# A change to a kernel

A Trainium2 kernel in raw Bass. Each change is traced through the code before it is run; then its result is given, and at the end why.

## The inputs

From the reference program:

~~~python
kernel_name = 'mk_adj_preln_d1_adj_256_28811c'
_drawn_inputs = setup_inputs
def setup_inputs(seed: int = 0):
    np.random.seed(seed)
    _w = jnp.asarray
    def _rec_inputs():
        import jax
        import jax.numpy as jnp
        _gk = jax.random.key(seed)
        x = -0.0005207 + 1.001 * jax.random.normal(jax.random.fold_in(_gk, 1), (8192, 256), jnp.float32)
        _w = (1.0 + jnp.arange(8192, dtype=jnp.float32)) ** -0.5
        _w = _w / _w.mean()
        _pij = jnp.clip(0.000488281 * _w[:, None] * _w[None, :], 0.0, 1.0)
        _a = jax.random.uniform(jax.random.fold_in(_gk, 2), (8192, 8192)) < _pij
        adj = _a.astype(jnp.int32)
        return x, adj
    x, adj = _rec_inputs()
    def _L0_gnn_setup():
        import jax, jax.numpy as jnp
        import numpy as np
        N, IN_DIM, OUT_DIM = (8192, 256, 256)
        NEG_INF = -1000000000.0
        key = jax.random.key(seed)
        k1, k2, k3, k4 = jax.random.split(key, 4)
        X = jax.random.normal(k1, (N, IN_DIM), dtype=jnp.float32)
        A = jax.random.randint(k2, (N, N), 0, 2).astype(jnp.int32)
        W_fc = jax.random.normal(k3, (IN_DIM, OUT_DIM), dtype=jnp.float32) * (1.0 / np.sqrt(IN_DIM))
        b_fc = jnp.zeros((OUT_DIM,), dtype=jnp.float32)
        w_att = jax.random.normal(k4, (2 * OUT_DIM,), dtype=jnp.float32) * (1.0 / np.sqrt(2 * OUT_DIM))
        b_att = jnp.zeros((), dtype=jnp.float32)
        return {'X': X, 'A': A, 'W_fc': W_fc, 'b_fc': b_fc, 'w_att': w_att, 'b_att': b_att}
    _L0_gnn_all = _L0_gnn_setup()
    _L0_gnn_in = {k: v for k, v in _L0_gnn_all.items() if k in ('W_fc', 'b_fc', 'w_att', 'b_att', )}
    del _L0_gnn_all
    return {
        "x": x,
        "adj": adj,
        "L0_gnn_W_fc": _L0_gnn_in["W_fc"],
        "L0_gnn_b_fc": _L0_gnn_in["b_fc"],
        "L0_gnn_w_att": _L0_gnn_in["w_att"],
        "L0_gnn_b_att": _L0_gnn_in["b_att"],
    }
def setup_inputs(seed=0):
    import zlib
    import numpy as np
    out = dict(_drawn_inputs(seed))
    spreads = {'L0_gnn_b_fc': (0.0, 0.1)}
    factors = {}
    for name, (base, spread) in spreads.items():
        noise = np.random.default_rng([zlib.crc32(name.encode()), seed]).standard_normal(out[name].shape)
        drawn = base * np.exp(spread * noise) if base else spread * noise
        out[name] = jnp.asarray(drawn.astype(out[name].dtype))
    for name, factor in factors.items():
        out[name] = (out[name] * factor).astype(out[name].dtype)
    return out
~~~

## The kernel

This version passes the check below. Parts that the changes do not touch are left out, as marked.

~~~python
from contextlib import ExitStack
import concourse.bass as bass
from concourse import mybir
ALU = mybir.AluOpType
ACT = mybir.ActivationFunctionType
AX = mybir.AxisListType
F32, F16, I32 = mybir.dt.float32, mybir.dt.float16, mybir.dt.int32
F8, BF16 = mybir.dt.float8e4, mybir.dt.bfloat16
P = 128
N = 8192
D = 256
NT = N // P
KH = D // P
LN_EPS = 1e-5
NV = D + 1
NE = D + 2
PITCH = 264
HIGH = PITCH
GT = 4
NG = NT // GT
DC = GT // 2
Q = 4
QP = P // Q
F = P // QP
CW = N // Q
PACK = 4
CWORDS = CW // PACK
PAIRS = NT // 2
QUARTER_ORDER = (0, 2, 1, 3)
RAW_TILES = 4
RAW = RAW_TILES * F
AHEAD = 6
# ... lines 33 to 40 stand in the diff
TOP = 32768.0
TINY = 1e-20
RSTD_STEPS = 5
EPI_STEPS = 7
NEG_INF = -1e9
MAX_SPREAD = 6.0
MAX_DEPTH = 1e8
MIN_G, MAX_G = 1e-12, 1e15
GEN_STEPS = 7
def build(nc, x, adj, w_fc, b_fc, w_att, b_att, scratch, out):
    with ExitStack() as ctx:
        def sb(name, shape, dt=F32):
            return ctx.enter_context(nc.sbuf_tensor(name, shape, dt))
        def sem(name):
            return ctx.enter_context(nc.semaphore(name))
        g_mem = sb("g_mem", [P, SHIFT + NT, PITCH])
        raw = sb("raw", [P, RAW, CW], BF16)
# ... lines 58 to 70 stand in the diff
        g_part = sb("g_part", [P, GT, D])
        ident = sb("ident", [P, P])
        ones_n = sb("ones_n", [P, P])
        eps = sb("eps", [P, 1])
        w_norm_sq = sb("w_norm_sq", [P, 1])
        w_norm = sb("w_norm", [P, 1])
        g_bound = sb("g_bound", [P, 1])
        inv_bound = sb("inv_bound", [P, 1])
# ... lines 79 to 85 stand in the diff
        direct = sb("direct", [P, 1], I32)
        neg_m = sb("neg_m", [P, 1])
        s_dst = sb("s_dst", [P, NT])
        e = sb("e", [P, NT])
        es = sb("es", [P, NT])
        den = sb("den", [P, 1])
        rden = sb("rden", [P, 1])
        lonely = sb("lonely", [P, 1])
        e_sums = sb("e_sums", [P, 2])
        late = sb("late", [P, 3 * GT, D])
        g_ext = g_mem[:, SHIFT:]
        slots = g_mem[:].rearrange("p t c -> p (t c)").bitcast(F16).rearrange("p (t c) -> p t c", c=2 * PITCH)
        low, high = slots[:, :, 0:D], slots[:, :, HIGH:HIGH + D]
        high_e = slots[:, :, HIGH:HIGH + D + 2]
# ... lines 100 to 108 stand in the diff
        base = late[:, 9]
        g_sum, g_mean = late[:, 10], late[:, 11]
        w_work = turned[:, RING - 1].rearrange("p t f b -> p (t f b)").bitcast(F32).rearrange("p (j k d) -> p j k d", j=4, k=KH)
        w_prod, w_sq = w_work[:, 0:2], w_work[:, 2]
        gen_adj = raw[:, 0:2 * F].rearrange("p f c -> p (f c)").bitcast(I32)
        gen_edge = gen_adj.bitcast(F32)
        gen_scores = raw[:, 2 * F:RAW].rearrange("p f c -> p (f c)").bitcast(F32)
        gen_blocks = gen_scores.rearrange("p (a t) -> p t a", t=NT)
        gen_s_dst = turned[:].rearrange("p h t f b -> p (h t f b)").bitcast(F32)
        gen_turned = y_t[:, :, 0:P]
        row_max, neg_row_max = den, lonely
        acc = ctx.enter_context(nc.psum_tensor("acc", [P, RING, 512], F32))
# ... lines 121 to 128 stand in the diff
        ident_ready = sem("ident_ready")
        consts = sem("consts")
        w_ready = sem("w_ready")
        w_sq_ready = sem("w_sq_ready")
        norms_psum = sem("norms_psum")
        norm_max = sem("norm_max")
        norm_root = sem("norm_root")
        bound_step = sem("bound_step")
        stats_done = sem("stats_done")
        var_ready = sem("var_ready")
        std_ready = sem("std_ready")
        rstd_step = sem("rstd_step")
        neg_mean_ready = sem("neg_mean_ready")
        y_dve = sem("y_dve")
        y_act = sem("y_act")
        yt_psum = sem("yt_psum")
        yt_ready = sem("yt_ready")
        g_psum = sem("g_psum")
        g_ready = sem("g_ready")
        part_sum = sem("part_sum")
        g_sum_ready = sem("g_sum_ready")
# ... lines 150 to 155 stand in the diff
        e_ready = sem("e_ready")
# ... lines 157 to 164 stand in the diff
        epi_step = sem("epi_step")
        out_ready = sem("out_ready")
        shift_step = sem("shift_step")
        check_step = sem("check_step")
        gen_setup = sem("gen_setup")
        gen_scratch = sem("gen_scratch")
        gen_s_dst_in = sem("gen_s_dst_in")
        gen_adj_in = sem("gen_adj_in")
        gen_x_in = sem("gen_x_in")
# ... lines 174 to 181 left out
        x_groups = x.rearrange("(p g n) d -> g p n d", p=P, n=GT)
        x_tiles = x.rearrange("(i p) d -> i p d", p=P)
        out_tiles = out.rearrange("(i p) d -> i p d", p=P)
        adj_quarters = adj.rearrange("(i f b) (q c) -> i q b f c", f=F, b=QP, q=Q)
# ... lines 186 to 188 left out
        def load_tile(i, slot):
            for q in QUARTER_ORDER:
                nc.gpsimd.dma_start(raw[q * QP:(q + 1) * QP, F * slot:F * (slot + 1)], adj_quarters[i, q]).then_inc(raw_in[slot], 16)
        def wait(eng, s, count):
            if not isinstance(count, int) or count > 0:
                eng.wait_ge(s, count)
        def is_direct(eng):
            eng.wait_ge(check_step, 6)
            return eng.value_load(direct[0:1, 0:1], min_val=0, max_val=1)
# ... lines 198 to 213 stand in the diff
            def store(i, slot):
                sp.wait_ge(out_ready, i + 1)
                sp.dma_start(out_tiles[i], y_out[:, slot]).then_inc(stored[slot], 16)
            def direct_rows():
                for i in range(RING):
                    load_residual(i, i)
                with sp.Fori(0, NT // RING - 1) as w:
                    for n in range(RING):
                        store(RING * w + n, n)
# ... lines 223 to 225 left out
                for slot in range(RING):
                    sp.wait_ge(stored[slot], 16 * (NT // RING))
            def general_rows():
                sp.wait_ge(s_dst_kept, 1)
                sp.dma_start(scratch.rearrange("(p t) -> p t", t=NT), s_dst[:]).then_inc(gen_scratch, 16)
                sp.wait_ge(gen_scratch, 16)
                sp.wait_ge(transposed, FIRST_ROWS * F)
                sp.dma_start(gen_s_dst, scratch.partition_broadcast(P)).then_inc(gen_s_dst_in, 16)
                for slot in range(RAW_TILES):
                    sp.wait_ge(raw_in[slot], 16 * Q * (1 + (slot < AHEAD - RAW_TILES)))
                def row_tile(w):
                    wait(sp, gen_step, GEN_STEPS * (w - 1) + 4)
                    sp.dma_start(gen_adj, adj_rows[w]).then_inc(gen_adj_in, 16)
                    wait(sp, gen_out, w)
                    sp.dma_start(x_res[:, 0], x_rows[w]).then_inc(gen_x_in, 16)
                    sp.wait_ge(gen_out, w + 1)
                    sp.dma_start(out_rows[w], y_out[:, 0]).then_inc(gen_stored, 16)
                row_tile(0)
                with sp.Fori(1, NT) as w:
                    row_tile(w)
                sp.wait_ge(gen_stored, 16 * NT)
            with sp.If(is_direct(sp) > 0):
                direct_rows()
            with sp.Else():
# ... lines 250 to 293 stand in the diff
                    for n in range(RAW_TILES):
                        next_tile(RAW_TILES * w + n, n)
        @block.tensor
# ... lines 297 to 324 stand in the diff
            pe.wait_ge(w_ready, 1)
            two_groups(0)
            pe.wait_ge(w_sq_ready, 1)
            pe.wait_ge(consts, 2)
            for k in range(KH):
                mm = nc.tensor.matmul(side_acc[:, 0, 0:D], ones_n[:], w_sq[:, k], start=(k == 0), stop=(k == KH - 1))
            mm.then_inc(norms_psum, 1)
# ... lines 332 to 337 stand in the diff
                    return nc.tensor.matmul(acc[:, bank, 0:D], turned_t, low[:, t], start=False, stop=False)
                def high_product():
                    return nc.tensor.matmul(acc[:, bank, 0:D + 2], turned_t, high_e[:, t], start=(t == 0), stop=(t == NT - 1))
                if t == 0:
                    high_product()
                    return low_product()
                low_product()
                return high_product()
# ... lines 346 to 354 stand in the diff
                        for t in range(first, end):
                            mm = products(row, row, t)
                        if end == NT:
                            mm.then_inc(summed, 1)
                    if end == NT - LAST_PIECE:
                        pe.wait_ge(g_sum_ready, 1)
                        nc.tensor.matmul(side_acc[:, 1, 0:D], ones_n[:], g_sum, start=True, stop=True).then_inc(g_mean_psum, 1)
                def row_tile(i, bank, slot):
                    pe.wait_ge(transposed, F * (i + 1))
                    wait(pe, out_ready, i - RING + 1)
                    pe.nop(nofuse=True)
                    for t in range(NT):
                        mm = products(bank, slot, t)
                    mm.then_inc(summed, 1)
                for i in range(FIRST_ROWS, RING):
                    row_tile(i, i, i)
                with pe.Fori(1, NT // RING) as w:
                    for n in range(RING):
                        row_tile(RING * w + n, n, n)
            def general_products():
                pe.wait_ge(g_ready, NT)
                pe.wait_ge(gen_setup, 2)
                def row_tile(w):
                    pe.wait_ge(gen_exp, w + 1)
                    wait(pe, gen_out, w)
                    for t in range(NT + 1):
                        if t < NT:
                            wait(pe, gen_turn_ready, NT * w + t - 1)
                            nc.tensor.transpose(turn_acc[:, t % 2, 0:P], gen_blocks[:, t], ident[:]).then_inc(gen_turn_psum, 1)
                        if t > 0:
                            pe.wait_ge(gen_turn_ready, NT * w + t)
                            nc.tensor.matmul(acc[:, 0, 0:NV], gen_turned[:, (t - 1) % 2], g_ext[:, t - 1, 0:NV],
                                             start=(t == 1), stop=(t == NT)).then_inc(gen_product, 1)
                row_tile(0)
                with pe.Fori(1, NT) as w:
                    row_tile(w)
            with pe.If(is_direct(pe) > 0):
                direct_products()
            with pe.Else():
                general_products()
        @block.scalar
# ... lines 396 to 435 stand in the diff
                    group(w, k)
            for k in range(2):
# ... lines 438 to 474 stand in the diff
                    nc.scalar.activation(gen_scores, gen_scores, ACT.Exp, bias=neg_row_max[:, 0:1]).then_inc(gen_exp, 1)
                    for t in range(NT):
                        act.wait_ge(gen_turn_psum, NT * w + t + 1)
                        wait(act, gen_product, NT * w + t - 1)
                        nc.scalar.activation(gen_turned[:, t % 2], turn_acc[:, t % 2, 0:P], ACT.Copy).then_inc(gen_turn_ready, 1)
                row_tile(0)
                with act.Fori(1, NT) as w:
                    row_tile(w)
            with act.If(is_direct(act) > 0):
                direct_parts()
            with act.Else():
                general_exponentials()
        @block.vector
# ... lines 488 to 501 stand in the diff
                    nc.vector.reciprocal(group_rstd, std[:, GT * g:GT * (g + 1)]).then_inc(rstd_step, 1)
# ... lines 503 to 540 stand in the diff
                                                              in1=wa_b[:, half * D:(half + 1) * D],
                                                              scale=1.0, scalar=0.0, op0=ALU.mult, op1=ALU.add,
                                                              accum_out=w_ext[:, k, D + j:D + j + 1])
                last.then_inc(w_ready, 1)
            def squares():
# ... lines 546 to 551 stand in the diff
                                                   accum_out=shift_terms[:, 1 + j:2 + j]).then_inc(shift_step, 1)
                dve.wait_ge(shift_step, 2)
                nc.vector.tensor_reduce(row_shift[:], shift_terms[:], AX.X, ALU.add).then_inc(shift_step, 1)
            def largest_norm():
                dve.wait_ge(norms_psum, 1)
                nc.vector.tensor_reduce(w_norm_sq[:], side_acc[:, 0, 0:D], AX.X, ALU.max).then_inc(norm_max, 1)
            def bound():
                dve.wait_ge(norm_root, 1)
                nc.vector.tensor_scalar(g_bound[:], w_norm[:], TINY, None, ALU.max).then_inc(bound_step, 1)
# ... lines 561 to 563 left out
                nc.vector.tensor_scalar(e_scale[:], inv_bound[:], TOP, None, ALU.mult).then_inc(bound_step, 1)
            def make_mask(i, f, slot, use):
                dve.wait_ge(raw_in[slot], 16 * Q * use)
                wait(dve, transposed, F * (i - 1) + f + 1)
                dve.nop(nofuse=True)
                nc.vector.tensor_scalar(mask[:, f], raw[:, F * slot + f], 0.0, None, ALU.is_gt, saturate=False).then_inc(masked, 1)
            def transpose_mask(i, slot, f):
                dve.wait_ge(masked, F * i + f + 1)
                wait(dve, summed, i - RING + 1)
                nc.vector.transpose(turned[:, slot, :, f], words[:, f]).then_inc(transposed, 1)
            def first_masks(j):
                i, f = j // (2 * F), j % F
                if j // F % 2 == 0:
# ... lines 577 to 606 stand in the diff
            nc.vector.tensor_scalar(spread, extremes_all[:, 0:1], extremes_all[:, 1:2], MAX_SPREAD, ALU.add, ALU.is_le).then_inc(check_step, 1)
            dve.wait_ge(bound_step, 3)
            dve.wait_ge(e_ready, 1)
            nc.vector.tensor_scalar(es[:], e[:], e_scale[:, 0:1], None, ALU.mult).then_inc(es_ready, 1)
            nc.vector.tensor_scalar(e_high, e[:], TOP, None, ALU.mult).then_inc(es_ready, 1)
            dve.wait_ge(es_ready, 2)
            nc.vector.scalar_tensor_tensor(e_low, e[:], TOP, e_high, ALU.mult, ALU.subtract).then_inc(es_ready, 1)
            dve.wait_ge(shift_step, 3)
            nc.vector.scalar_tensor_tensor(depth, extremes_all[:, 1:2], extremes_all[:, 2:3], row_shift[:],
                                           ALU.add, ALU.subtract).then_inc(check_step, 1)
# ... lines 617 to 621 left out
            nc.vector.tensor_reduce(direct[:], checks[:], AX.X, ALU.min).then_inc(check_step, 1)
            def low_part(t):
                dve.wait_ge(hi_ready, t + 1)
                nc.vector.scalar_tensor_tensor(low[:, t], g_ext[:, t, 0:D], es[:, bass.ds(t, 1)], high[:, t],
                                               ALU.mult, ALU.subtract).then_inc(lo_dve, 1)
            def epilogue(w, n):
                i = RING * w + n
                dve.wait_ge(x_res_in[n], 16 * (w + 1))
                nc.vector.tensor_tensor(shifted, x_res[:, n], b_all[:], ALU.add).then_inc(epi_step, 1)
                dve.wait_ge(summed, i + 1)
                nc.vector.tensor_copy(e_sums[:], acc[:, n, D:NE]).then_inc(epi_step, 1)
                dve.wait_ge(epi_step, EPI_STEPS * i + 2)
                nc.vector.tensor_scalar(lonely[:], e_sums[:, 0:1], 0.0, None, ALU.is_equal).then_inc(epi_step, 1)
                nc.vector.tensor_scalar(den[:], e_sums[:, 0:1], e_sums[:, 1:2], TINY, ALU.add, ALU.max).then_inc(epi_step, 1)
                dve.wait_ge(epi_step, EPI_STEPS * i + 4)
                nc.vector.tensor_scalar(den[:], den[:], inv_bound[:, 0:1], None, ALU.mult).then_inc(epi_step, 1)
                dve.wait_ge(epi_step, EPI_STEPS * i + 5)
                nc.vector.reciprocal(rden[:], den[:]).then_inc(epi_step, 1)
                nc.vector.scalar_tensor_tensor(base, g_mean, lonely[:, 0:1], shifted, ALU.mult, ALU.add).then_inc(epi_step, 1)
                dve.wait_ge(epi_step, EPI_STEPS * i + 7)
                wait(dve, stored[n], 16 * w)
                nc.vector.scalar_tensor_tensor(y_out[:, n], acc[:, n, 0:D], rden[:, 0:1], base,
                                               ALU.mult, ALU.add).then_inc(out_ready, 1)
            def ring(w):
                for n in range(RING):
                    i = RING * w + n
                    for f in range(F):
                        make_mask(i, f, n, w + 1)
                    epilogue(w - 1, n)
                    for f in range(F):
# ... lines 652 to 674 stand in the diff
                for n in range(RING):
# ... lines 676 to 683 stand in the diff
                def row_tile(w):
                    dve.wait_ge(gen_adj_in, 16 * (w + 1))
                    nc.vector.tensor_scalar(gen_edge, gen_adj, 0.0, None, ALU.is_gt).then_inc(gen_step, 1)
                    dve.wait_ge(gen_step, GEN_STEPS * w + 1)
                    wait(dve, gen_product, NT * w)
                    nc.vector.scalar_tensor_tensor(gen_scores, gen_s_dst, e[:, bass.ds(w, 1)], gen_edge,
                                                   ALU.add, ALU.mult).then_inc(gen_step, 1)
                    dve.wait_ge(gen_step, GEN_STEPS * w + 2)
                    nc.vector.tensor_scalar(gen_edge, gen_edge, 1.0, -NEG_INF, ALU.subtract, ALU.mult).then_inc(gen_step, 1)
                    dve.wait_ge(gen_step, GEN_STEPS * w + 3)
                    nc.vector.tensor_tensor(gen_scores, gen_scores, gen_edge, ALU.add).then_inc(gen_step, 1)
                    dve.wait_ge(gen_step, GEN_STEPS * w + 4)
                    nc.vector.tensor_reduce(row_max[:], gen_scores, AX.X, ALU.max).then_inc(gen_step, 1)
                    dve.wait_ge(gen_step, GEN_STEPS * w + 5)
                    nc.vector.tensor_scalar(neg_row_max[:], row_max[:], -1.0, None, ALU.mult).then_inc(gen_step, 1)
                    dve.wait_ge(gen_x_in, 16 * (w + 1))
                    nc.vector.tensor_tensor(shifted, x_res[:, 0], b_all[:], ALU.add).then_inc(gen_step, 1)
# ... lines 701 to 704 left out
                    wait(dve, gen_stored, 16 * w)
                    nc.vector.scalar_tensor_tensor(y_out[:, 0], acc[:, 0, 0:D], rden[:, 0:1], shifted,
                                                   ALU.mult, ALU.add).then_inc(gen_out, 1)
                row_tile(0)
                with dve.Fori(1, NT) as w:
# ... lines 710 to 715 left out
def kernel(**inputs):
# ... lines 717 to 727 left out
    args.append(nc.dram_tensor("scratch", (N,), F32, kind="Internal").ap())
    args.append(nc.dram_tensor("out", (N, D), F32, kind="ExternalOutput").ap())
# ... lines 730 to 732 left out
~~~

## The check

Each version is built for the chip and then run in the instruction-level simulator with its race detector on. The run must end, and the outputs must be finite and agree with the reference within bounds. A version can fail by a data race, a semaphore race, a deadlock, NaN or inf, wrong values, a read of memory that it has not written, or a refusal by the build. The simulator fills memory that was never written with NaN and refuses most reads of bytes that still belong to an earlier tile.

## Change 1, to the kernel above

~~~diff
--- before.py
+++ after.py
@@ -33,8 +33,9 @@
 RING = 4
 UNROLL = 8
 FIRST_ROWS = 3
-POOL_PART = 2
-DVE_PARTS = [0, 1, 3]
+PAIRS_G = GT // 2
+STATS_AFTER = {0: (1,), 1: (2,), 2: (3,), 3: (4, 5), 4: (6,), 5: (7, 8), 6: (9,), 7: (10,), 9: (11,), 11: (12,), 12: (13,), 13: (14,), 14: (15,)}
+EARLY_STEPS = [0] * 7 + [2, 3, 2, 3, 1, 1, 1, 1, 3]
 LAST_PIECE = 12
 PIECES = [(0, 2), (2, 4)] + [(t, t + 4) for t in range(4, NT - LAST_PIECE, 4)] + [(NT - LAST_PIECE, NT)]
 SHIFT = 8
@@ -58,13 +59,13 @@
         mask = sb("mask", [P, F, CW], F8)
         turned = sb("turned", [P, RING, CWORDS // QP, F, QP], I32)
         stats = sb("stats", [P, GT, 6])
-        mean_var = sb("mean_var", [P, 2, GT, 2])
-        neg_mean = sb("neg_mean", [P, 2, GT - DC])
+        mean_var = sb("mean_var", [P, NG, GT, 2])
+        neg_mean = sb("neg_mean", [P, NG, GT - DC])
         std = sb("std", [P, NT])
         rstd = sb("rstd", [P, NT])
         var_eps = sb("var_eps", [P, GT])
         newton = sb("newton", [P, GT])
-        y_t = sb("y_t", [P, 2, NE])
+        y_t = sb("y_t", [P, 2, 2 * D])
         w_ext = sb("w_ext", [P, KH, NE])
         wa_b = sb("wa_b", [P, 2 * D])
         b_all = sb("b_all", [P, D])
@@ -79,7 +80,8 @@
         e_scale = sb("e_scale", [P, 1])
         extremes = sb("extremes", [P, 3])
         least = sb("least", [P, 2])
-        extremes_all = sb("extremes_all", [P, 3])
+        max_row = sb("max_row", [3, 1])
+        max_diag = sb("max_diag", [3, 3])
         shift_terms = sb("shift_terms", [P, 3])
         row_shift = sb("row_shift", [P, 1])
         checks = sb("checks", [P, 4])
@@ -100,9 +102,6 @@
         e_high, e_low = slots[:, 0:NT, HIGH + D], slots[:, 0:NT, HIGH + D + 1]
         words = mask[:].rearrange("p f c -> p (f c)").bitcast(I32).rearrange("p (f a t) -> p f t a", f=F, a=QP)
         at = turned[:].rearrange("p h t f b -> p (h t f b)").bitcast(F8).rearrange("p (h t m r) -> p h t m r", h=RING, m=P, r=PACK)
-        x_in = [g_mem[:, GT * k:GT * (k + 1)].rearrange("p t c -> p (t c)")[:, 0:GT * D].rearrange("p (n d) -> p n d", n=GT)
-                for k in range(2)]
-        scaled = y_t[:, :, 0:D]
         y = late[:, 0:2 * GT].rearrange("p (k n) d -> p k n d", k=2)
         x_res, y_out = late[:, 0:RING], late[:, RING:2 * RING]
         shifted = late[:, 8]
@@ -121,8 +120,11 @@
         turn_acc = ctx.enter_context(nc.psum_tensor("turn_acc", [P, 2, 512], F32))
         side_acc = ctx.enter_context(nc.psum_tensor("side_acc", [P, 2, 512], F32))
         g_acc = acc
+        extremes_all = side_acc[:, 1, D:D + 3]
         weights_in = sem("weights_in")
-        x_in_s = [[sem(f"x_in_{k}_{who}") for who in ("dve", "act")] for k in range(2)]
+        biases_in = sem("biases_in")
+        x_in = [sem(f"x_in_{g}") for g in range(NG)]
+        x_first_in = sem("x_first_in")
         raw_in = [sem(f"raw_in_{k}") for k in range(RAW_TILES)]
         x_res_in = [sem(f"x_res_in_{k}") for k in range(RING)]
         stored = [sem(f"stored_{k}") for k in range(RING)]
@@ -150,6 +152,8 @@
         g_mean_psum = sem("g_mean_psum")
         g_mean_ready = sem("g_mean_ready")
         extremes_ready = sem("extremes_ready")
+        extremes_turned = sem("extremes_turned")
+        max_step = sem("max_step")
         extremes_all_ready = sem("extremes_all_ready")
         neg_m_ready = sem("neg_m_ready")
         s_dst_kept = sem("s_dst_kept")
@@ -157,8 +161,6 @@
         es_ready = sem("es_ready")
         hi_ready = sem("hi_ready")
         lo_dve = sem("lo_dve")
-        scaled_ready = sem("scaled_ready")
-        lo_pool = sem("lo_pool")
         masked = sem("masked")
         transposed = sem("transposed")
         summed = sem("summed")
@@ -198,16 +200,10 @@
         block = ctx.enter_context(nc.Block())
         @block.sync
         def _(sp):
-            def load_x(w):
-                for k in range(2):
-                    wait(sp, y_dve, DC * (2 * w + k - 1))
-                    sp.dma_start(x_in[k][:, 0:DC], x_groups[2 * w + k][:, 0:DC]).then_inc(x_in_s[k][0], 16)
-                    wait(sp, y_act, (GT - DC) * (2 * w + k - 1))
-                    sp.dma_start(x_in[k][:, DC:GT], x_groups[2 * w + k][:, DC:GT]).then_inc(x_in_s[k][1], 16)
-            for w in range(2):
-                load_x(w)
-            with sp.Fori(2, NG // 2) as w:
-                load_x(w)
+            sp.dma_start(g_ext[:, 0:DC, 0:D], x_groups[0][:, 0:DC]).then_inc(x_first_in, 16)
+            sp.dma_start(g_ext[:, DC:GT, 0:D], x_groups[0][:, DC:GT]).then_inc(x_in[0], 16)
+            for g in range(1, NG):
+                sp.dma_start(g_ext[:, GT * g:GT * (g + 1), 0:D], x_groups[g]).then_inc(x_in[g], 16)
             def load_residual(i, slot):
                 wait(sp, out_ready, i - RING + 1)
                 sp.dma_start(x_res[:, slot], x_tiles[i]).then_inc(x_res_in[slot], 16)
@@ -250,44 +246,37 @@
                 general_rows()
         @block.gpsimd
         def _(pool):
-            for i in range(RAW_TILES):
-                load_tile(i, i)
             nc.gpsimd.memset(ident[:], 0.0).then_inc(ident_ready, 1)
             pool.wait_ge(ident_ready, 1)
             nc.gpsimd.affine_select(out=ident[:], in_=ident[:], compare_op=ALU.not_equal, fill=1.0, base=0,
                                     pattern=[[-1, P]], channel_multiplier=1).then_inc(ident_ready, 1)
+            pool.wait_ge(x_in[NG - 1], 16)
+            for i in range(RAW_TILES):
+                load_tile(i, i)
             pool.wait_ge(g_ready, GT)
             nc.gpsimd.tensor_copy(g_part[:], g_ext[:, 0:GT, 0:D]).then_inc(part_sum, 1)
             def add_group(g):
                 pool.wait_ge(g_ready, GT * (g + 1))
                 pool.wait_ge(part_sum, g)
                 nc.gpsimd.tensor_tensor(g_part[:], g_part[:], g_ext[:, bass.ds(g * GT, GT), 0:D], ALU.add).then_inc(part_sum, 1)
-            with pool.Fori(1, NG - 1) as g:
+            with pool.Fori(1, 7) as g:
                 add_group(g)
-            pool.wait_ge(extremes_ready, 3)
-            nc.gpsimd.partition_all_reduce(extremes_all[:], extremes[:], P, bass.bass_isa.ReduceOp.max).then_inc(extremes_all_ready, 1)
-            add_group(NG - 1)
-            def low_parts(w):
-                for half in range(2):
-                    g = 2 * w + half
-                    t = 4 * g + POOL_PART
-                    pool.wait_ge(hi_ready, t + 1)
-                    wait(pool, lo_pool, g - 1)
-                    nc.gpsimd.tensor_tensor(scaled[:, half], g_ext[:, t, 0:D], es[:, bass.ds(t, 1)].to_broadcast([P, D]),
-                                            ALU.mult).then_inc(scaled_ready, 1)
-                    pool.wait_ge(scaled_ready, g + 1)
-                    nc.gpsimd.tensor_tensor(low[:, t], scaled[:, half], high[:, t],
-                                            ALU.subtract).then_inc(lo_pool, 1)
-            low_parts(0)
-            for i in range(RAW_TILES, AHEAD):
-                pool.wait_ge(masked, F * (i - RAW_TILES + 1))
-                load_tile(i, i % RAW_TILES)
+            pool.wait_ge(masked, F)
+            load_tile(RAW_TILES, 0)
+            with pool.Fori(7, 12) as g:
+                add_group(g)
+            pool.wait_ge(masked, 2 * F)
+            load_tile(RAW_TILES + 1, 1)
+            with pool.Fori(12, NG) as g:
+                add_group(g)
+            pool.wait_ge(part_sum, NG)
+            nc.gpsimd.tensor_tensor(g_part[:, 0:2], g_part[:, 0:2], g_part[:, 2:4], ALU.add).then_inc(part_sum, 1)
+            pool.wait_ge(part_sum, NG + 1)
+            nc.gpsimd.tensor_tensor(g_sum, g_part[:, 0], g_part[:, 1], ALU.add).then_inc(g_sum_ready, 1)
             def next_tile(i, slot):
                 pool.wait_ge(masked, F * (i - RAW_TILES + 1))
                 load_tile(i, slot)
             with pool.If(is_direct(pool) > 0):
-                with pool.Fori(1, NT // UNROLL) as w:
-                    low_parts(w)
                 for i in range(AHEAD, 2 * RAW_TILES):
                     next_tile(i, i % RAW_TILES)
                 with pool.Fori(2, NT // RAW_TILES) as w:
@@ -297,28 +286,31 @@
         def _(pe):
             pe.wait_ge(ident_ready, 2)
             def turn(w, m):
-                t = 2 * GT * w + m
-                g, n = 2 * w + m // GT, m % GT
-                if n < DC:
-                    pe.wait_ge(y_dve, DC * g + n + 1)
+                q = 2 * PAIRS_G * w + m
+                g, k = 2 * w + m // PAIRS_G, m // PAIRS_G % 2
+                if m % PAIRS_G == 0:
+                    pe.wait_ge(y_dve, DC * (g + 1))
                 else:
-                    pe.wait_ge(y_act, (GT - DC) * g + n - DC + 1)
-                wait(pe, yt_ready, t - 1)
-                for k in range(KH):
-                    mm = nc.tensor.transpose(turn_acc[:, m % 2, k * P:(k + 1) * P],
-                                             y[:, m // GT % 2, m % GT, k * P:(k + 1) * P], ident[:])
+                    pe.wait_ge(y_act, (GT - DC) * (g + 1))
+                wait(pe, yt_ready, q - 1)
+                for n in range(2):
+                    for h in range(KH):
+                        mm = nc.tensor.transpose(turn_acc[:, m % 2, n * D + h * P:n * D + (h + 1) * P],
+                                                 y[:, k, m % PAIRS_G * 2 + n, h * P:(h + 1) * P], ident[:])
                 mm.then_inc(yt_psum, 1)
             def times_w(w, m):
-                t = 2 * GT * w + m
-                pe.wait_ge(yt_ready, t + 1)
-                wait(pe, g_ready, t - GT + 1)
-                for k in range(KH):
-                    mm = nc.tensor.matmul(g_acc[:, m % GT, 0:NE], y_t[:, m % 2, k * P:(k + 1) * P], w_ext[:, k],
-                                          start=(k == 0), stop=(k == KH - 1))
-                mm.then_inc(g_psum, 1)
+                q = 2 * PAIRS_G * w + m
+                pe.wait_ge(yt_ready, q + 1)
+                for n in range(2):
+                    t = 2 * q + n
+                    wait(pe, g_ready, t - GT + 1)
+                    for h in range(KH):
+                        mm = nc.tensor.matmul(g_acc[:, (2 * m + n) % GT, 0:NE], y_t[:, m % 2, n * D + h * P:n * D + (h + 1) * P], w_ext[:, h],
+                                              start=(h == 0), stop=(h == KH - 1))
+                    mm.then_inc(g_psum, 1)
             def two_groups(w, last=False):
-                for m in range(2 * GT):
-                    if not (last and m == 2 * GT - 1):
+                for m in range(2 * PAIRS_G):
+                    if not (last and m == 2 * PAIRS_G - 1):
                         turn(w, m + 1)
                     times_w(w, m)
             turn(0, 0)
@@ -332,6 +324,10 @@
             with pe.Fori(1, NG // 2 - 1) as w:
                 two_groups(w)
             two_groups(NG // 2 - 1, last=True)
+            pe.wait_ge(extremes_ready, 3)
+            nc.tensor.transpose(side_acc[0:3, 0, 0:P], extremes[:], ident[:]).then_inc(extremes_turned, 1)
+            pe.wait_ge(max_step, 2)
+            nc.tensor.matmul(extremes_all, ones_n[0:3, :], max_diag[:], start=True, stop=True).then_inc(extremes_all_ready, 1)
             def products(bank, slot, t):
                 turned_t = at[:, slot, t // PACK, :, t % PACK]
                 def low_product():
@@ -346,9 +342,7 @@
             def direct_products():
                 pe.wait_ge(es_ready, 3)
                 for first, end in PIECES:
-                    from_pool = sum(t % 4 == POOL_PART for t in range(end))
-                    pe.wait_ge(lo_dve, end - from_pool)
-                    wait(pe, lo_pool, from_pool)
+                    pe.wait_ge(lo_dve, end)
                     for row in range(FIRST_ROWS):
                         if first == 0:
                             pe.wait_ge(transposed, F * (row + 1))
@@ -396,40 +390,49 @@
         def _(act):
             act.dma_start(w_ext[:, :, 0:D], w_fc.rearrange("(k p) d -> p k d", p=P)).then_inc(weights_in, 16)
             act.dma_start(wa_b[:], w_att.partition_broadcast(P)).then_inc(weights_in, 16)
-            act.dma_start(b_all[:], b_fc.partition_broadcast(P)).then_inc(weights_in, 16)
-            act.dma_start(shift_terms[:, 0:1], b_att.partition_broadcast(P)).then_inc(weights_in, 16)
+            act.dma_start(b_all[:], b_fc.partition_broadcast(P)).then_inc(biases_in, 16)
+            act.dma_start(shift_terms[:, 0:1], b_att.partition_broadcast(P)).then_inc(biases_in, 16)
             act.wait_ge(consts, 2)
-            def deviation(w, k):
-                g = 2 * w + k
+            def deviation(g):
                 act.wait_ge(var_ready, GT * (g + 1))
-                nc.scalar.activation(std[:, bass.ds(GT * g, GT)], mean_var[:, k, :, 1], ACT.Sqrt, bias=eps[:, 0:1]).then_inc(std_ready, 1)
-            def centre(w, k, n):
-                g = 2 * w + k
+                nc.scalar.activation(std[:, bass.ds(GT * g, GT)], mean_var[:, bass.ds(g, 1), :, 1], ACT.Sqrt, bias=eps[:, 0:1]).then_inc(std_ready, 1)
+            def centre(g, k, n):
                 act.wait_ge(neg_mean_ready, g + 1)
-                wait(act, yt_psum, GT * (g - 1))
-                nc.scalar.activation(y[:, k, n], x_in[k][:, n], ACT.Relu, bias=neg_mean[:, k, n - DC:n - DC + 1]).then_inc(y_act, 1)
-            def turned_y(t, slot):
-                act.wait_ge(yt_psum, t + 1)
-                wait(act, g_psum, t - 1)
-                nc.scalar.activation(y_t[:, slot, 0:D], turn_acc[:, slot, 0:D], ACT.Copy).then_inc(yt_ready, 1)
+                wait(act, yt_psum, PAIRS_G * (g - 1))
+                nc.scalar.activation(y[:, k, n], g_ext[:, bass.ds(GT * g + n, 1), 0:D], ACT.Relu,
+                                     bias=neg_mean[:, bass.ds(g, 1), n - DC:n - DC + 1]).then_inc(y_act, 1)
+            def turned_y(q, slot):
+                act.wait_ge(yt_psum, q + 1)
+                wait(act, g_psum, 2 * (q - 1))
+                nc.scalar.activation(y_t[:, slot], turn_acc[:, slot], ACT.Copy).then_inc(yt_ready, 1)
             def scaled_g(g, n):
                 act.wait_ge(g_psum, GT * g + n + 1)
                 act.wait_ge(rstd_step, RSTD_STEPS * (g + 1))
                 nc.scalar.activation(g_ext[:, GT * g + n, 0:NE], g_acc[:, n, 0:NE], ACT.Copy, scale=rstd[:, bass.ds(GT * g + n, 1)]).then_inc(g_ready, 1)
             def group(w, k, last=False):
                 g = 2 * w + k
-                for n in range(GT):
-                    turned_y(GT * g + n, n % 2)
-                    if not isinstance(g, int) or g > 0:
-                        scaled_g(g - 1, n)
-                    if n == 0 and not last:
-                        deviation(w + k, 1 - k)
-                    if 1 <= n <= GT - DC and not last:
-                        centre(w + k, 1 - k, DC + n - 1)
-            deviation(0, 0)
-            for n in range(DC, GT):
-                centre(0, 0, n)
-            group(0, 0)
+                turned_y(PAIRS_G * g, 0)
+                if not last:
+                    deviation(g + 1)
+                scaled_g(g - 1, 2)
+                scaled_g(g - 1, 3)
+                if not last:
+                    centre(g + 1, 1 - k, 2)
+                turned_y(PAIRS_G * g + 1, 1)
+                scaled_g(g, 0)
+                scaled_g(g, 1)
+                if not last:
+                    centre(g + 1, 1 - k, 3)
+            deviation(0)
+            centre(0, 0, 2)
+            centre(0, 0, 3)
+            turned_y(0, 0)
+            turned_y(1, 1)
+            deviation(1)
+            centre(1, 1, 2)
+            centre(1, 1, 3)
+            scaled_g(0, 0)
+            scaled_g(0, 1)
             group(0, 1)
             with act.Fori(1, 3) as w:
                 for k in range(2):
@@ -438,37 +441,30 @@
                 group(3, k)
             act.wait_ge(norm_max, 1)
             nc.scalar.activation(w_norm[:], w_norm_sq[:], ACT.Sqrt, scale=float(D * N)).then_inc(norm_root, 1)
-            with act.Fori(4, 6) as w:
-                for k in range(2):
-                    group(w, k)
-            with act.Fori(6, NG // 2 - 1) as w:
+            with act.Fori(4, NG // 2 - 1) as w:
                 for k in range(2):
                     group(w, k)
             group(NG // 2 - 1, 0)
             group(NG // 2 - 1, 1, last=True)
-            for n in range(GT):
+            for n in range(2, GT):
                 scaled_g(NG - 1, n)
             act.preload_act_table(ACT.Exp)
             act.wait_ge(neg_m_ready, 1)
             nc.scalar.activation(e[:], g_ext[:, :, D], ACT.Exp, bias=neg_m[:, 0:1]).then_inc(e_ready, 1)
             def high_part(w, n):
                 t = UNROLL * w + n
-                before = UNROLL // 4 * w + (n - SHIFT) // 4
-                if n % 4 == POOL_PART:
-                    wait(act, lo_pool, before + 1)
-                else:
-                    wait(act, lo_dve, 3 * before + DVE_PARTS.index(n % 4) + 1)
+                wait(act, lo_dve, t - SHIFT + 1)
                 nc.scalar.activation(high[:, t], g_ext[:, t, 0:D], ACT.Copy, scale=es[:, bass.ds(t, 1)]).then_inc(hi_ready, 1)
             act.wait_ge(es_ready, 1)
             for n in range(SHIFT):
                 high_part(0, n)
             def direct_parts():
-                with act.Fori(1, NT // UNROLL - 1) as w:
+                with act.Fori(1, NT // UNROLL) as w:
+                    act.wait_ge(part_sum, 2 * w)
                     for n in range(UNROLL):
                         high_part(w, n)
-                act.wait_ge(part_sum, NG)
-                for n in range(UNROLL):
-                    high_part(NT // UNROLL - 1, n)
+                act.wait_ge(g_mean_psum, 1)
+                nc.scalar.activation(g_mean, side_acc[:, 1, 0:D], ACT.Copy).then_inc(g_mean_ready, 1)
             def general_exponentials():
                 def row_tile(w):
                     act.wait_ge(gen_step, GEN_STEPS * w + 6)
@@ -488,14 +484,11 @@
         def _(dve):
             nc.vector.memset(ones_n[:], 1.0 / N).then_inc(consts, 1)
             nc.vector.memset(eps[:], LN_EPS).then_inc(consts, 1)
-            def statistics(g, k, n):
-                nc.vector.bn_stats(stats[:, n], x_in[k][:, n]).then_inc(stats_done, 1)
-            def aggregate(k, n):
-                nc.vector.bn_aggr(mean_var[:, k, n], stats[:, n]).then_inc(var_ready, 1)
-            def centre(k, n):
-                nc.vector.tensor_scalar(y[:, k, n], x_in[k][:, n], mean_var[:, k, n, 0:1], 0.0,
-                                        ALU.subtract, ALU.max).then_inc(y_dve, 1)
-            def newton_step(g, k, step):
+            def statistics(g, n):
+                nc.vector.bn_stats(stats[:, n], g_ext[:, GT * g + n, 0:D]).then_inc(stats_done, 1)
+            def aggregate(g, n):
+                nc.vector.bn_aggr(mean_var[:, g, n], stats[:, n]).then_inc(var_ready, 1)
+            def newton_step(g, step):
                 group_rstd = rstd[:, GT * g:GT * (g + 1)]
                 if step == 0:
                     dve.wait_ge(std_ready, g + 1)
@@ -503,38 +496,38 @@
                 if step == 1:
                     dve.wait_ge(rstd_step, RSTD_STEPS * g + 1)
                     nc.vector.tensor_tensor(newton[:], group_rstd, group_rstd, ALU.mult).then_inc(rstd_step, 1)
-                    nc.vector.tensor_scalar(var_eps[:], mean_var[:, k, :, 1], LN_EPS, None, ALU.add).then_inc(rstd_step, 1)
+                    nc.vector.tensor_scalar(var_eps[:], mean_var[:, g, :, 1], LN_EPS, None, ALU.add).then_inc(rstd_step, 1)
                 if step == 2:
                     dve.wait_ge(rstd_step, RSTD_STEPS * g + 3)
                     nc.vector.scalar_tensor_tensor(newton[:], newton[:], -0.5, var_eps[:], ALU.mult, ALU.mult).then_inc(rstd_step, 1)
                 if step == 3:
                     dve.wait_ge(rstd_step, RSTD_STEPS * g + 4)
                     nc.vector.scalar_tensor_tensor(group_rstd, newton[:], 1.5, group_rstd, ALU.add, ALU.mult).then_inc(rstd_step, 1)
-            def group(w, k, meanwhile=None):
-                g = 2 * w + k
-                before = not isinstance(g, int) or g > 0
+            def group_statistics(g, newton_of=None):
+                if g == 0:
+                    dve.wait_ge(x_first_in, 16)
+                else:
+                    dve.wait_ge(x_in[g], 16)
                 for n in range(GT + 1):
-                    if n == 0:
-                        dve.wait_ge(x_in_s[k][0], 16 * (w + 1))
-                    if n == DC:
-                        dve.wait_ge(x_in_s[k][1], 16 * (w + 1))
+                    if g == 0 and n == DC:
+                        dve.wait_ge(x_in[0], 16)
                     if n < GT:
-                        statistics(g, k, n)
-                        if before:
-                            newton_step(g - 1, 1 - k, n)
+                        statistics(g, n)
+                        if newton_of is not None:
+                            newton_step(newton_of, n)
                     if n > 0:
                         dve.wait_ge(stats_done, GT * g + n)
-                        aggregate(k, n - 1)
+                        aggregate(g, n - 1)
                 dve.wait_ge(var_ready, GT * (g + 1))
-                wait(dve, y_act, (GT - DC) * (g - 1))
-                nc.vector.tensor_scalar(neg_mean[:, k], mean_var[:, k, DC:GT, 0], -1.0, None, ALU.mult).then_inc(neg_mean_ready, 1)
-                if meanwhile is not None:
-                    first_masks(meanwhile)
-                wait(dve, yt_psum, GT * (g - 1))
+                nc.vector.tensor_scalar(neg_mean[:, g], mean_var[:, g, DC:GT, 0], -1.0, None, ALU.mult).then_inc(neg_mean_ready, 1)
+            def centre(g):
+                dve.wait_ge(var_ready, GT * (g + 1))
+                wait(dve, yt_psum, PAIRS_G * (g - 1))
                 for n in range(DC):
-                    centre(k, n)
+                    nc.vector.tensor_scalar(y[:, g % 2, n], g_ext[:, GT * g + n, 0:D], mean_var[:, g, n, 0:1], 0.0,
+                                            ALU.subtract, ALU.max).then_inc(y_dve, 1)
             def weights():
-                dve.wait_ge(weights_in, 64)
+                dve.wait_ge(weights_in, 32)
                 for j, half in ((0, 1), (1, 0)):
                     for k in range(KH):
                         last = nc.vector.tensor_tensor_reduce(out=w_prod[:, j, k], in0=w_ext[:, k, 0:D],
@@ -546,6 +539,7 @@
                 nc.vector.tensor_tensor(w_sq, w_ext[:, :, 0:D], w_ext[:, :, 0:D], ALU.mult).then_inc(w_sq_ready, 1)
             def shift():
                 dve.wait_ge(w_ready, 1)
+                dve.wait_ge(biases_in, 32)
                 for j in range(2):
                     nc.vector.tensor_tensor_reduce(out=w_prod[:, j, 0], in0=b_all[:], in1=wa_b[:, j * D:(j + 1) * D],
                                                    scale=1.0, scalar=0.0, op0=ALU.mult, op1=ALU.add,
@@ -577,30 +571,42 @@
                     make_mask(i, f, i, 1)
                 else:
                     transpose_mask(i, i, f)
-            group(0, 0)
+            group_statistics(0)
+            centre(0)
             weights()
-            group(0, 1)
+            group_statistics(1, newton_of=0)
+            centre(1)
             squares()
             shift()
-            for j in range(2, NG):
-                group(j // 2, j % 2, meanwhile=j - 2)
-                if j == 4:
+            group_statistics(2, newton_of=1)
+            done = 0
+            for g in range(2, NG):
+                centre(g)
+                ahead = STATS_AFTER.get(g, ())
+                for k, later in enumerate(ahead):
+                    group_statistics(later, newton_of=g if k == 0 else None)
+                if g == 4:
                     largest_norm()
-                if j == 10:
+                if g == 8:
                     bound()
-            for step in range(GT):
-                newton_step(NG - 1, 1, step)
-            for j in range(NG - 2, 4 * F):
-                first_masks(j)
+                for j in range(EARLY_STEPS[g]):
+                    if not ahead:
+                        newton_step(g, j)
+                    first_masks(done + j)
+                if not ahead:
+                    for step in range(EARLY_STEPS[g], GT):
+                        newton_step(g, step)
+                done += EARLY_STEPS[g]
             dve.wait_ge(g_ready, NT)
             nc.vector.tensor_reduce(extremes[:, 0:1], g_ext[:, :, D], AX.X, ALU.max).then_inc(extremes_ready, 1)
             nc.vector.tensor_reduce(least[:], g_ext[:, :, D:NE].rearrange("p t c -> p c t"), AX.X, ALU.min).then_inc(extremes_ready, 1)
             dve.wait_ge(extremes_ready, 2)
             nc.vector.tensor_scalar(extremes[:, 1:3], least[:], -1.0, None, ALU.mult).then_inc(extremes_ready, 1)
             nc.vector.tensor_copy(s_dst[:], g_ext[:, :, D]).then_inc(s_dst_kept, 1)
-            for f in range(F):
-                make_mask(2, f, 2, 1)
-            transpose_mask(2, 2, 0)
+            dve.wait_ge(extremes_turned, 1)
+            nc.vector.tensor_reduce(max_row[:], side_acc[0:3, 0, 0:P], AX.X, ALU.max).then_inc(max_step, 1)
+            dve.wait_ge(max_step, 1)
+            nc.vector.tensor_scalar(max_diag[:], ident[0:3, 0:3], max_row[:, 0:1], float(N), ALU.mult, ALU.mult).then_inc(max_step, 1)
             dve.wait_ge(extremes_all_ready, 1)
             nc.vector.tensor_scalar(neg_m[:], extremes_all[:, 0:1], -1.0, None, ALU.mult).then_inc(neg_m_ready, 1)
             spread, depth = checks[:, 0:1], checks[:, 1:2]
@@ -652,23 +658,18 @@
                         transpose_mask(i, n, f)
             def low_parts(w):
                 for n in range(UNROLL):
-                    if n % 4 != POOL_PART:
-                        low_part(UNROLL * w + n)
+                    low_part(UNROLL * w + n)
             low_parts(0)
-            for f in range(1, F):
-                transpose_mask(2, 2, f)
+            for j in range(done, FIRST_ROWS * 2 * F):
+                first_masks(j)
             def direct_rows():
                 for f in range(F):
                     with dve.Fori(max(1, f * NT // UNROLL // F), (f + 1) * NT // UNROLL // F) as w:
                         low_parts(w)
-                    if f == 0:
-                        dve.wait_ge(part_sum, NG)
-                        nc.vector.tensor_reduce(g_sum, g_part[:].rearrange("p n d -> p d n"), AX.X, ALU.add).then_inc(g_sum_ready, 1)
                     make_mask(3, f, 3, 1)
-                dve.wait_ge(g_mean_psum, 1)
-                nc.vector.tensor_copy(g_mean, side_acc[:, 1, 0:D]).then_inc(g_mean_ready, 1)
                 for f in range(F):
                     transpose_mask(3, 3, f)
+                dve.wait_ge(g_mean_ready, 1)
                 ring(1)
                 with dve.Fori(2, NT // RING) as w:
                     ring(w)
@@ -676,8 +677,7 @@
                     epilogue(NT // RING - 1, n)
             def general_rows():
                 nc.vector.tensor_scalar(e[:], g_ext[:, :, D + 1], row_shift[:, 0:1], None, ALU.add).then_inc(gen_setup, 1)
-                dve.wait_ge(lo_dve, SHIFT // 4 * 3)
-                dve.wait_ge(lo_pool, SHIFT // 4)
+                dve.wait_ge(lo_dve, SHIFT)
                 nc.vector.memset(g_ext[:, :, D], 1.0).then_inc(gen_setup, 1)
                 dve.wait_ge(gen_setup, 2)
                 dve.wait_ge(gen_s_dst_in, 16)
~~~

### Trace

1. The diff in order.
- Constants: POOL_PART and DVE_PARTS go; PAIRS_G = 2, STATS_AFTER and EARLY_STEPS come.
- Buffers: mean_var and neg_mean get one entry per group, y_t becomes [P,2,512], max_row and max_diag are new, and extremes_all moves to side_acc bank 1, columns 256:259. x_in buffers and scaled go.
- Semaphores: biases_in, x_in[0..15], x_first_in, extremes_turned and max_step come; scaled_ready and lo_pool go.
- Sync: x goes straight into g_ext with no reuse wait.
- Pool: raw loads follow x; tiles 4 and 5 load between add_groups; g_sum is made here; all_reduce and low_parts go.
- PE: tiles turn in pairs; the extremes get a transpose and a matmul; products wait on lo_dve only.
- ACT: new group order, high_part wait, part_sum waits, g_mean copy.
- DVE: statistics run ahead, the masks move, all low parts are here.

2. Space. g_mem 76032, raw 65536, mask 8192, turned 32768: 182528. stats 96, mean_var 512, neg_mean 128, std and rstd 512, var_eps and newton 32: 183808. y_t 4096, w_ext 2064, wa_b 2048, b_all 1024, g_part 4096: 197136. ident and ones_n 1024, s_dst/e/es 768, late 12288: 211216. About 19 small tensors at 32 bytes each add 608: 211824. The Trainium skill on SBUF gives about 208 KiB usable, 212992. It fits. PSUM is 4+2+2 banks, all eight.

3. Is x in g_ext overwritten by g too early? scaled_g(g,n) waits `g_psum >= GT*g+n+1`. That matmul needs yt_ready, then yt_psum, then y_dve 2(g+1) for tiles 0,1 or y_act 2(g+1) for tiles 2,3. The DVE centre waits for var_ready 4(g+1), so the bn_stats reads are over. The ACT centre waits neg_mean_ready, which follows the same var_ready. Every x reader precedes the write.

4. x arrival. Group 0: tiles 0,1 wait x_first_in; x_in[0] is awaited at n = DC before statistics of tile 2. Later groups wait x_in[g]. ACT's x reads follow neg_mean_ready, behind those waits.

5. Pair buffers. turn q waits yt_ready q-1, so q-2 has left turn_acc[q%2]; four 128-column pieces fill exactly 2 KiB. turned_y(q) waits g_psum 2(q-1), covering both tiles of pair q-2 in y_t. times_w tile t waits g_ready t-3, so tile t-4 has left its bank. At q=2: tiles 4,5, banks 0,1, g_ready 1,2. At q=31: tiles 62,63, g_ready 59,60. y[k] is rewritten after yt_psum 2(g-1), the turns of group g-2.

6. Startup cycle? ACT: turned 0, turned 1, dev 1, centre 1, scaled 0 and 1, turned 2, dev 2, scaled 2,3, centre, turned 3. PE: turn 0, turn 1, times 0, turn 2, times 1, turn 3, times 2, turn 4, times 3. times 2 needs g_ready 2; that needs g_psum 2 and rstd_step 5. Group 0's Newton steps sit in group_statistics(1), whose std_ready 1 is deviation(0). turn 4 needs y_dve 6 from centre(2), after squares and shift, which do not wait for PE. times 3 needs g_ready 4, from g_psum 4 of times 1. It advances.

7. Running ahead: statistics come as 3; 4,5; 6; 7,8; 9; 10; none at 8; 11; none at 10; 12; 13; 14; 15. Each group is ready before its centre. Newton is called once per group: inside the first later statistics, or, at g=8,10,15, steps 0..2 among three masks and then step 3. Each contributes 5. newton[] reuse waits 5g+1, which includes the previous five increments. At g=15, deviation(15) lies in ACT group 14.

8. Could bound() at g=8 hang? It needs norm_root after ACT group 7. That group needs centre(7), dev(8), rstd_step 40 and neg_mean of 8; all precede bound() on DVE. largest_norm at g=4 needs norms_psum, issued after two_groups(0). Both close.

9. Masks. EARLY_STEPS has 16 entries, nonzero sum 17: row 0 mask and transpose, row 1 mask and transpose, mask 0 of row 2. Row 2 mask 0 waits transposed 5, already produced. Steps 17..23 follow low_parts(0). Pool's masked 4 and 8 are reached inside the 17, so pool can finish add_group without needing direct rows. Slots 0 and 1 are reloaded only after their four masks. Slot 3 of turned still holds w_work, but rows 0..2 do not use it.

10. Extremes. PE waits extremes_ready 3 and transposes [128,3] into side_acc[0:3,0,0:128]. The norms read of bank 0 finished through norm_max, norm_root and the later bound wait. DVE reduces, then forms ident*max*8192; ident is ordered through extremes_turned, since PE waited ident_ready 2. The matmul multiplies by 1/8192 with K=3, giving each maximum in all 128 rows. ones_n was awaited by consts 2.

11. Operands: spread and depth each take one tensor from PSUM plus a PSUM pointer scalar. The Trainium skill on PSUM permits one PSUM tensor input and does not count pointer scalars. The g_mean matmul later writes bank 1, columns 0:256. Could it collide with these reads? PE enters direct_products after check_step 6, and es_ready follows neg_m_ready, so the DVE reads are complete. Its start clears bits, not data.

12. High and low overwrite. Slot t is g_ext tile t-8. high_part(t) waits lo_dve t-7, so low_part(t-8) has read the tile; ACT's own read preceded that through hi_ready. Pool's read: for w, tiles 8(w-1)..8w-1 are groups to 2w-1, needing part_sum 2w. w=1 waits 2, w=7 waits 14. Exact. low_part(t) waits hi_ready t+1 and inherits this. First eight slots hold no x any more.

13. Sum and mean. Pool waits 16, folds, waits 17, then writes late[:,10], which y (late 0..7) does not touch. PE uses it after g_sum_ready. ACT copies only after g_mean_psum; PE issues that before the last twelve tiles, whose high parts ACT has finished before this wait anyway. DVE waits g_mean_ready before the first epilogue. No cycle: end=52 needs rows 0..2 transposed and lo_dve 52, both earlier on DVE.

14. biases_in 32 precedes b_all and shift_terms reads; weights_in 32 covers w_ext and wa_b. In the general path lo_dve 8 replaces the split counts, matching low_parts(0); memset touches column 256 while pool reads 0:256.

15. Shapes: `mean_var[:, bass.ds(g, 1), :, 1]` is [P,1,4] beside [P,4], and the centre's input is [P,1,256] beside [P,256], with bias [P,1,1]. Element counts and order agree, partitions are dim 0. The Trainium skill does not say whether a builder objects to the unit dimension; this is the residual doubt.

16. No fault follows from the printed lines. The riskiest access is ACT's high_part over g tiles that pool still sums, closed by `act.wait_ge(part_sum, 2 * w)` with exactly the needed count. The forecast is a pass, with a small reserve for the unit dimensions and the tight space.

Verdict before the run: it passes the check (chance of passing: 85 in 100).

### Result

The version passed the check.

## Why change 1 passed

A near version deadlocked:

~~~text
DeadlockException: Deadlock detected!
simulate(): machine quiescent with 17 timeline(s) still parked — deadlock:
  core 0 I-259: parked on SemWait { wait: SyncWait { sync_type: semaphore, id: 149, ant_name: Some("g_ready"), wait_mode: sem_ge_reg, wait_value: None, wait_reg: Some("Pool_tmp_256") }, receive_overhead_ns: 8 }
  core 0 I-2807: parked on SemWait { wait: SyncWait { sync_type: semaphore, id: 146, ant_name: Some("yt_psum"), wait_mode: sem_ge_imm, wait_value: Some(13), wait_reg: None }, receive_overhead_ns: 4 }
[cut]
~~~

From that version to this one (the hunks that bear on the fault; one other is left out):

~~~diff
--- before.py
+++ after.py
@@ -503,5 +504,5 @@
                     dve.wait_ge(rstd_step, RSTD_STEPS * g + 4)
                     nc.vector.scalar_tensor_tensor(group_rstd, newton[:], 1.5, group_rstd, ALU.add, ALU.mult).then_inc(rstd_step, 1)
-            def group_statistics(g):
+            def group_statistics(g, newton_of=None):
                 if g == 0:
                     dve.wait_ge(x_first_in, 16)
@@ -513,6 +514,6 @@
                     if n < GT:
                         statistics(g, n)
-                        if g > 0:
-                            newton_step(g - 1, n)
+                        if newton_of is not None:
+                            newton_step(newton_of, n)
                     if n > 0:
                         dve.wait_ge(stats_done, GT * g + n)
@@ -574,24 +575,27 @@
             centre(0)
             weights()
-            group_statistics(1)
+            group_statistics(1, newton_of=0)
             centre(1)
             squares()
             shift()
-            group_statistics(2)
+            group_statistics(2, newton_of=1)
             done = 0
             for g in range(2, NG):
                 centre(g)
-                for ahead in STATS_AFTER.get(g, ()):
-                    group_statistics(ahead)
+                ahead = STATS_AFTER.get(g, ())
+                for k, later in enumerate(ahead):
+                    group_statistics(later, newton_of=g if k == 0 else None)
                 if g == 4:
                     largest_norm()
                 if g == 8:
                     bound()
-                for j in range(done, done + EARLY_STEPS[g]):
-                    first_masks(j)
+                for j in range(EARLY_STEPS[g]):
+                    if not ahead:
+                        newton_step(g, j)
+                    first_masks(done + j)
+                if not ahead:
+                    for step in range(EARLY_STEPS[g], GT):
+                        newton_step(g, step)
                 done += EARLY_STEPS[g]
-                if g == NG - 2:
-                    for step in range(GT):
-                        newton_step(NG - 1, step)
             dve.wait_ge(g_ready, NT)
             nc.vector.tensor_reduce(extremes[:, 0:1], g_ext[:, :, D], AX.X, ALU.max).then_inc(extremes_ready, 1)
~~~

The easiest place to break is DVE iteration g = 5, where `STATS_AFTER` gives `(7, 8)`: two groups of statistics run before `centre(6)`.

In the near version, each `group_statistics(g)` ran `newton_step(g - 1, n)`. `group_statistics(8)` therefore ran Newton 7, whose `dve.wait_ge(std_ready, g + 1)` asks for 8. That increment is `deviation(7)`, which ACT issues in group 6, after `turned_y(12)`. `turned_y(12)` waits `yt_psum` 13. PE's turn 12 waits `y_dve` 14, and only `centre(6)`, behind `group_statistics(8)` on DVE, supplies that. The message prints exactly this wait, `yt_psum` with `wait_value: Some(13)`. The Pool `g_ready` wait is likely a consequence. The DVE wait itself is not among the printed lines.

The passing version ties Newton to the group already centred: `group_statistics(later, newton_of=g if k == 0 else None)`. At g = 5, Newton 5 waits `std_ready` 6. `deviation(5)` stands in ACT group 4 after `turned_y(8)`, which `centre(4)` has already fed. The statistics of 8 carry no Newton step. The cycle depends on `deviation(7)` standing behind `turned_y(12)` in ACT's queue: its own `var_ready` 32 is already met by the statistics of group 7. The rule, that an in-order queue must not wait on work needing its own later instruction, comes from the code and the message.

On a chip. No chip run of this version is shown, and a pass in the simulator leaves that open.

The trace in hindsight. The forecast was right, but the deciding risk was only partly closed. Step 7 listed the right order ("4,5" and "7,8") and counted one Newton call per group, five increments each. It did not test `std_ready` against ACT's `turned_y` at the double statistics. Step 6 traced that loop for start-up only, and step 8 for `bound()`. Step 16 named the `part_sum` wait as the riskiest access, whereas the near run points at the Newton order. The pass settles step 15's doubt about unit dimensions and step 2's tight space of 211824 bytes for this build.

To carry over. When one engine's work is issued ahead of its group, follow each wait inside the advanced work through the other engines' queues, at the trip that runs furthest ahead, and see whether it needs an instruction still behind it.
